# A change to a kernel

A Trainium2 kernel in raw Bass. Each change is traced through the code before it is run; then its result is given, and at the end why.

## The inputs

From the reference program:

~~~python
kernel_name = 'mk_gnn_resnorm_d4_gnn_r16_982e66'
~~~

The reference program's inputs, by name, type and shape:

~~~text
x: float32 [3125, 128]
src: int32 [103125]
dst: int32 [103125]
edge_type_3: int32 [103125]
L0_gnn_W: float32 [3, 128, 128]
L0_gnn_a_src: float32 [3, 128]
L0_gnn_a_dst: float32 [3, 128]
L0_gnn_b: float32 [3, 128]
L1_gnn_g_in: float32 [128]
L1_gnn_be_in: float32 [128]
L1_gnn_w1: float32 [128, 256]
L1_gnn_b1: float32 [256]
L1_gnn_g1: float32 [256]
L1_gnn_be1: float32 [256]
L1_gnn_w2: float32 [256, 128]
L1_gnn_b2: float32 [128]
L1_gnn_g2: float32 [128]
L1_gnn_be2: float32 [128]
L2_gnn_W: float32 [3, 128, 128]
L2_gnn_att_src: float32 [3, 4, 32]
L2_gnn_att_dst: float32 [3, 4, 32]
L2_gnn_bias: float32 [3, 128]
L2_gnn_rel_w: float32 [3]
L3_gnn_wq: float32 [128, 128]
L3_gnn_bq: float32 [128]
L3_gnn_wk: float32 [128, 128]
L3_gnn_bk: float32 [128]
L3_gnn_wv: float32 [128, 128]
L3_gnn_bv: float32 [128]
L3_gnn_wo: float32 [128, 128]
L3_gnn_bo: float32 [128]
L3_gnn_w1: float32 [128, 512]
L3_gnn_b1: float32 [512]
L3_gnn_w2: float32 [512, 128]
L3_gnn_b2: float32 [128]
L3_gnn_g1: float32 [128]
L3_gnn_be1: float32 [128]
L3_gnn_g2: float32 [128]
L3_gnn_be2: float32 [128]
~~~

## The kernel

This version passes the check below. Parts that the changes do not touch are left out, as marked.

~~~python
from contextlib import ExitStack
import concourse.bass as bass
from concourse import mybir
F32 = mybir.dt.float32
F16 = mybir.dt.float16
BF16 = mybir.dt.bfloat16
I32 = mybir.dt.int32
U32 = mybir.dt.uint32
ALU = mybir.AluOpType
ACT = mybir.ActivationFunctionType
AX = mybir.AxisListType
N = 3125
P = 125
NB = N // P
D = 128
PAD = 128
ROWS = 128
# ... lines 18 to 21 left out
DG = 5
# ... lines 23 to 28 left out
WIN = 2
STAGES = 3
EPS = 1e-5
ROUND = 12582912.0
class Chain:
    def __init__(self, eng, sem, base=0):
        self.eng, self.sem, self.n, self.base = eng, sem, 0, base
    def __call__(self, ins):
        self.n += 1
        ins.then_inc(self.sem, 1)
        self.eng.wait_ge(self.sem, self.base + self.n)
# ... lines 40 to 47 left out
def prepare(nc, K, S):
# ... lines 49 to 51 left out
    with ExitStack() as ctx:
        sb = lambda name, shape, dt: ctx.enter_context(nc.sbuf_tensor(name, shape, dt))
# ... lines 54 to 67 left out
        rows = sb("rows_of", [P, DG], U32)
# ... lines 69 to 76 left out
        wt = sb("wt", [D, 6, D], F32)
# ... lines 78 to 85 left out
        with nc.Block() as block:
# ... lines 87 to 134 left out
            def _(v):
# ... lines 136 to 208 left out
                for j in range(DG):
                    v.wait_ge(turned, 2 * WIN * (j + 1))
                    got = K.ps[0:P, j, 0:2 * WIN * P].rearrange("p (w k g) -> p w k g", w=WIN, k=2)
# ... lines 212 to 216 left out
            def _(act):
                act.wait_ge(made, 1)
                for tile in (K.stage[:].rearrange("p a r h d -> p (a r h d)"), K.total[:].rearrange("p a h d -> p (a h d)")):
                    tile = tile.rearrange("p (n w) -> p n w", w=320)
                    act.activation(tile, K.zeros[:, 0:320].unsqueeze(1).to_broadcast([ROWS, tile.shape[1], 320]), ACT.Copy)
                act.wait_ge(relw_ready, 1)
                act.activation(K.relw[:, 3:6], K.relw[:, 0:3], ACT.Exp).then_inc(relw_exp, 1)
# ... lines 224 to 250 left out
def count_edges(nc, K, S):
# ... lines 252 to 256 left out
    with ExitStack() as ctx:
        sb = lambda name, shape, dt: ctx.enter_context(nc.sbuf_tensor(name, shape, dt))
# ... lines 259 to 262 left out
        (hot, counted, taken, summed, stored, diag, wide_hot, wide_used, moved) = (
            S("count_" + n) for n in ("hot", "counted", "taken", "summed", "stored", "diag",
                                      "wide_hot", "wide_used", "moved"))
        with nc.Block() as block:
            @block.gpsimd
            def _(pool):
                with pool.Fori(0, NB) as i:
                    pool.wait_ge(moved, 5 * i + 7)
                    for own in [stage[0:P, bass.ds(i % STAGES, 1), r, bass.ds(i, 1), 0:P] for r in range(R)] + \
                            [total[0:P, bass.ds(i % 2, 1), bass.ds(i, 1), 0:P]]:
                        own = own.rearrange("p a h d -> p (a h) d")
                        pool.tensor_tensor(own, own, K.ident16[0:P, 0:P].unsqueeze(1), ALU.add).then_inc(diag, 1)
            @block.vector
            def _(v):
                wide = v.value_load(K.wide[0:1, 0:1], min_val=0, max_val=1)
# ... lines 278 to 305 left out
            def _(pe):
# ... lines 307 to 318 left out
                wide = pe.value_load(K.wide[0:1, 0:1], min_val=0, max_val=1)
# ... lines 320 to 331 left out
                with pe.Else():
                    pe.sem_inc(wide_used, 1)
                    def five_groups(i):
                        for s in range(OHS):
                            pe.wait_ge(taken, i * OHS + s + 1)
# ... lines 337 to 353 left out
            def _(act):
                act.sem_inc(taken, OHS)
# ... lines 356 to 366 left out
                with act.Fori(0, NB) as i:
                    act.wait_ge(stored, 64 * i + 64)
                    for b in range(P // DG):
                        act.wait_ge(counted, i * (P // DG) + b + 1 + OHS)
                        dst = stage[0:P, bass.ds(i % STAGES, 1), :, :, DG * b:DG * (b + 1)]
                        act.activation(dst.rearrange("p a r h d -> p (a r h) d"),
                                       K.ps[0:P, b % OHS, 0:GW].rearrange("p (x d) -> p x d", d=DG),
                                       ACT.Copy).then_inc(taken, 1)
# ... lines 375 to 378 left out
            def _(sp):
                sp.sem_inc(stored, 64 * STAGES)
                with sp.Fori(0, NB) as i:
                    sp.wait_ge(diag, 4 * i + 4)
                    sp.wait_ge(stored, 64 * i + 64 * STAGES)
                    for r in range(R):
                        sp.dma_start(K.counts[r, :, bass.ds(i, 1)].rearrange("p a h d -> p (a h d)"),
                                     stage[:, bass.ds(i % STAGES, 1), r].rearrange("p a h d -> p (a h d)")).then_inc(stored, 16)
                    sp.dma_start(K.counts_all[:, bass.ds(i, 1)].rearrange("p a h d -> p (a h d)"),
                                 total[:, bass.ds(i % 2, 1)].rearrange("p a h d -> p (a h d)")).then_inc(stored, 16)
                sp.wait_ge(stored, 64 * NB + 64 * STAGES)
@phase
def turn_to_columns(nc, K, S, tag, src, dst):
    turned = S(tag + "_turned")
    with nc.Block() as block:
        @block.tensor
        def _(pe):
            for k in range(NB):
                pe.transpose(K.ps[:, k // 4, (k % 4) * P:(k % 4 + 1) * P], src[0:P, k, 0:D],
                             K.ident[0:P, 0:P]).then_inc(turned, 1)
        def move(eng, bank):
            eng.wait_ge(turned, min(4 * bank + 4, NB))
            w = min(4 * P, N - 4 * P * bank)
            out, got = dst[:, 4 * P * bank:4 * P * bank + w], K.ps[:, bank, 0:w]
            return out, got
        @block.vector
        def _(v):
            for bank in range(0, 7, 2):
                out, got = move(v, bank)
                v.tensor_copy(out, got)
        @block.scalar
        def _(act):
# ... lines 411 to 436 stand in the diff
        sb = lambda name, shape, dt: ctx.enter_context(nc.sbuf_tensor(tag + name, shape, dt))
        st = sb("st", [D, 7, 6], F32)
        mv = sb("mv", [D, 2], F32)
        sc = sb("sc", [D, 2], F32)
        own, rstd, turned, filled_v, filled_a = (S(tag + "_" + n) for n in
                                                 ("own", "rstd", "turned", "filledv", "filleda"))
        with nc.Block() as block:
            def bank(eng, m):
                eng.wait_ge(turned, min(4 * m + 4, NB))
                w = min(500, N - 500 * m)
                return z[:, 500 * m:500 * m + w], K.ps[:, m, 0:w]
            if rows is not None:
                @block.tensor
                def _(pe):
                    for k in range(NB):
                        pe.transpose(K.ps[:, k // 4, (k % 4) * P:(k % 4 + 1) * P], rows[0:P, k, 0:D],
                                     K.ident[0:P, 0:P]).then_inc(turned, 1)
            @block.vector
            def _(v):
                link = Chain(v, own)
                for m in range(7):
                    if rows is not None and m % 2 == 0:
                        dst, got = bank(v, m)
                        v.tensor_scalar(dst, got, 1.0 if bias is None else bias, None,
                                        ALU.mult if bias is None else ALU.add).then_inc(filled_v, 1)
# ... lines 462 to 480 left out
            def _(act):
                if rows is not None:
                    for m in range(1, 7, 2):
                        dst, got = bank(act, m)
                        act.activation(dst, got, ACT.Identity, bias=0.0 if bias is None else bias).then_inc(filled_a, 1)
                act.wait_ge(own, 3)
                act.activation(mv[:, 1:2], mv[:, 1:2], ACT.Sqrt).then_inc(rstd, 1)
                act.wait_ge(own, 5 + (g is not None) + (b is not None))
                act.activation(out[:, 1700:N], z[:, 1700:N], ACT.Relu if relu else ACT.Identity,
                               bias=sc[:, 1:2], scale=sc[:, 0:1])
@phase
def rows_norm(nc, K, S, tag, x, cols=None, dst=None, store=None):
    PIECES = ((0, 12), (12, 20), (20, NB))
    by_act = lambda k: k < 16 or k == 24
    with ExitStack() as ctx:
        sb = lambda name, shape, dt: ctx.enter_context(nc.sbuf_tensor(tag + name, shape, dt))
# ... lines 497 to 499 left out
        summed, own, known, rstd, scaled, by_a, by_v, turned, stored = (S(tag + "_" + n) for n in (
# ... lines 501 to 504 left out
        with nc.Block() as block:
# ... lines 506 to 523 left out
            def _(v):
# ... lines 525 to 536 left out
                def scale(p):
# ... lines 538 to 557 left out
            def _(act):
                for p, (k0, k1) in enumerate(PIECES):
# ... lines 560 to 562 left out
                    for k in range(k0, k1):
                        if by_act(k):
                            act.activation(x[:, k], read(k), ACT.Identity, bias=shift[:, k:k + 1],
                                           scale=mv[:, k, 1:2]).then_inc(by_a, 1)
# ... lines 567 to 571 left out
            if store is not None:
                @block.sync
                def _(sp):
                    rows = store.rearrange("(b p) f -> p b f", p=P)
                    for k0, k1 in PIECES:
                        sp.wait_ge(by_a, done_a(k1))
                        sp.wait_ge(by_v, k1 - done_a(k1))
                        for h in (slice(0, 112), slice(112, P)):
                            sp.dma_start(rows[h, k0:k1], x[h, k0:k1]).then_inc(stored, 16)
                    sp.wait_ge(stored, 32 * len(PIECES))
class Scores:
    def __init__(self, sb, S, H, F, hx, rooms):
        self.H, self.F, self.W, self.sign, self.hx = H, F, D + 2 * H, 1.0 if H == 1 else -1.0, hx
        self.rooms = rooms
        self.val = sb("val", [P, rooms, 5, H, 2, F], F32)
        self.gmax = sb("gmax", [P, 2, H + 1], F32)
        self.piece = sb("piece", [P, 5], F32)
# ... lines 589 to 597 left out
        self.parts = self.mv[:, :, 0:4 * H * F].rearrange("p b (h c f) -> p b h c f", h=H, c=2)
# ... lines 599 to 628 left out
    def high(self, act, q):
        s = slice(5 * q, 5 * q + 5)
        act.wait_ge(self.vals_ready, 4 * q + 4)
        act.activation(self.parts[:, s, :, 0], self.val[:, q % self.rooms].rearrange("p b h a f -> p b h (a f)"),
                       ACT.Copy).then_inc(self.part, 1)
    def factors(self, v, link):
        H, F, FH, hx, u, val, thr, gmax = self.H, self.F, D // self.H, self.hx, self.u, self.val, self.thr, self.gmax
        for q in range(5):
            v.wait_ge(self.projv, 5 * q + 5)
            ins = v.tensor_reduce(self.piece[:, q:q + 1], hx[:, 5 * q:5 * q + 5, 0:D], AX.XY, ALU.max,
                                  apply_absolute_value=True)
# ... lines 640 to 663 left out
        val = self.val[:, q % self.rooms]
# ... lines 665 to 671 left out
    def low(self, v, q):
        s = slice(5 * q, 5 * q + 5)
        v.wait_ge(self.part, q + 1)
        v.tensor_tensor(self.parts[:, s, :, 1], self.val[:, q % self.rooms].rearrange("p b h a f -> p b h (a f)"),
                        self.parts[:, s, :, 0], ALU.subtract).then_inc(self.ready, 1)
@phase
def layer_one(nc, K, S, tag, k, counts, z, degree=False):
    F, AHEAD = D + 2, 3
    VALUES_AFTER, LOW_AFTER = {1: 2, 6: 3, 11: 4}, {3: 1, 8: 2, 13: 3, 18: 4}
    HIGH_AFTER = {1: 1, 3: 2, 7: 3, 12: 4}
    with ExitStack() as ctx:
        sb = lambda name, shape, dt: ctx.enter_context(nc.sbuf_tensor(tag + name, shape, dt))
        hx = sb("hx", [P, NB, D + 8], F32)
        Q = Scores(sb, lambda n: S(tag + "_" + n), 1, F, hx, 5)
        ad = sb("ad", [P, NB, PAD], F32)
        ct = sb("ct", [ROWS, 5, 5, 5, PAD], F16)
# ... lines 688 to 692 left out
        landed = [S(f"{tag}_landed{c}") for c in range(5)]
        (padded, mready, turns, below, masked, used, full, half, drained, root) = (S(tag + "_" + n) for n in (
            "padded", "mready", "turns", "below", "masked", "used", "full", "half", "drained", "root"))
# ... lines 696 to 700 left out
        with nc.Block() as block:
            @block.gpsimd
            def _(pool):
                pool.memset(ad[:, :, P:PAD], 0.0).then_inc(padded, 1)
                pool.wait_ge(Q.mx, 2)
                pool.partition_all_reduce(Q.gmax[:, 1], Q.gmax[:, 0], P, bass.bass_isa.ReduceOp.max).then_inc(Q.mxr, 1)
            @block.sync
            def _(sp):
                for c in range(5):
                    sp.dma_start(ct[:, c], counts[:, 0:5, 5 * c:5 * c + 5]).then_inc(landed[c], 16)
                with sp.Fori(1, 5) as g:
                    first = sp.snap(5 * g)
                    ready_first(sp, first)
                    for c in range(5):
                        sp.wait_ge(used, 25 * g + 5 * c + 5)
                        sp.dma_start(ct[:, c], counts[:, bass.ds(first, 5), 5 * c:5 * c + 5]).then_inc(landed[c], 16)
# ... lines 717 to 822 left out
            def _(pe):
                Q.project(pe, K, k, P, K.wext[:, k, D + 1:D + 2].to_broadcast([D, P]))
                pe.sem_inc(used, 25)
                def turn(g, first):
# ... lines 827 to 851 left out
def layer_heads(nc, K, S, tag, k, counts, r):
    H, F, AHEAD = 4, 33, 3
# ... lines 854 to 856 left out
    with ExitStack() as ctx:
        sb = lambda name, shape, dt: ctx.enter_context(nc.sbuf_tensor(tag + name, shape, dt))
        hx = sb("hx", [P, NB, D + 8], F32)
        num = hx[:].rearrange("p b f -> p (b f)")[:, 0:NB * HF].rearrange("p (b h f) -> p b h f", b=NB, h=H)
        Q = Scores(sb, lambda n: S(tag + "_" + n), H, F, hx, 2)
        ct = sb("ct", [ROWS, 5, 5, 5, PAD], F16)
# ... lines 863 to 868 left out
        landed = [S(f"{tag}_landed{c}") for c in range(5)]
        (padded, adst, ad_landed, masked, used, full, scaled, drained, mready, turns) = (
            S(tag + "_" + n) for n in ("padded", "adst", "ad_landed", "masked", "used", "full", "scaled", "drained",
                                       "mready", "turns"))
        with nc.Block() as block:
            @block.gpsimd
            def _(pool):
                pool.memset(adr[:, :, P:PAD], 0.0).then_inc(padded, 1)
                pool.wait_ge(Q.mx, 2)
                pool.partition_all_reduce(Q.gmax[:, 1], Q.gmax[:, 0], P, bass.bass_isa.ReduceOp.max).then_inc(Q.mxr, 1)
            @block.sync
            def _(sp):
# ... lines 881 to 890 left out
                with sp.Fori(1, 5) as g:
                    slot, first = sp.snap(g % 2), sp.snap(5 * g)
                    made, had = sp.snap(25 * g + 1), sp.snap(16 * g + 16)
# ... lines 894 to 903 left out
            def _(act):
                def turn(g, first=False):
                    act.wait_ge(ad_landed, 16 * g + 32)
                    for s in range(NB):
                        act.wait_ge(masked, 25 * g + s + 1)
                        act.sem_inc(turns, 1)
                        for n, h in enumerate(by_act(s)):
                            act.activation(msk[:, s % 5, n], ad[:, bass.ds(g % 2, 1), h]
                                           .rearrange("p a (b d) -> p (a b) d", d=PAD),
                                           ACT.Sigmoid, bias=Q.thr[:, 1, s, h:h + 1],
                                           scale=-STEEP).then_inc(mready, 1)
                        if first and s < 2:
                            Q.high(act, s + 3)
                Q.move_and_exp(act, K, adr)
                for q in range(3):
                    Q.high(act, q)
                turn(0, True)
                with act.Fori(1, 5) as g:
                    turn(g)
            @block.vector
            def _(v):
# ... lines 925 to 940 left out
                def low(q):
                    s = slice(5 * q, 5 * q + 5)
                    Q.low(v, q)
                    for p in range(2):
                        if p == 1:
                            v.wait_ge(Q.ready, 3 * q + 1)
                        v.tensor_scalar(Q.mv[:, s, (4 + p) * HF:(5 + p) * HF].rearrange("p b (h f) -> p b h f", h=H),
                                        Q.parts[:, s, :, p].rearrange("p b h (a f) -> p b h a f", a=2)[:, :, :, 1],
                                        -1.0, None, ALU.mult).then_inc(Q.ready, 1)
# ... lines 950 to 966 left out
                if r == 0:
                    bias = K.rows[0:P, 0:D]
# ... lines 969 to 1006 left out
            def _(pe):
                Q.project(pe, K, k, H, K.wext[:, k, D + H:D + 2 * H])
                pe.sem_inc(used, 25)
                def turn(g, first):
                    for s in range(NB):
                        if s % 5 == 0:
                            pe.wait_ge(landed[s // 5], 16 * g + 16)
                            if first:
                                pe.wait_ge(Q.ready, 3 * (s // 5) + 3)
                        pe.wait_ge(masked, 25 * g + s + 6)
                        vs = Q.mv[:, s]
                        for b in range(5):
                            if s == 0:
                                if first:
                                    pe.wait_ge(Q.adt, b + 1)
                                pe.wait_ge(drained, 5 * g + b + 1)
# ... lines 1023 to 1029 left out
                            for p in range(2):
                                ins = pe.matmul(K.ps[:, b, 0:2 * HF].rearrange("p (h a f) -> p h a f", h=H, a=2)[:, :, 1],
                                                ct[0:P, s // 5, b, s % 5],
                                                vs[:, (4 + p) * HF:(5 + p) * HF].rearrange("p (h f) -> p h f", h=H),
                                                start=False, stop=False, skip_group_check=True)
                            if s == NB - 1 and b < 4:
                                ins.then_inc(full, 1)
                        ins.then_inc(used, 1)
# ... lines 1038 to 1126 stand in the diff
    EXP_AT = 18
    LINKS = 6
    with ExitStack() as ctx:
        sb = lambda name, shape, dt: ctx.enter_context(nc.sbuf_tensor(tag + name, shape, dt))
        cT = sb("cT", [128, 5, 5, PAD], F16)
        cnt = sb("cnt", [P, 5], F32)
        kl = sb("kl", [P, 5, D], F32)
        pr = sb("pr", [P, 2, H * H * DH], F32)
        s = sb("s", [P, 5, H, H], F32)
# ... lines 1136 to 1155 stand in the diff
                            if j == 0:
                                pe.wait_ge(landed[g], 16 * c + 16)
                            pe.wait_ge(moved, 25 * c + (n - 3 if n >= 3 else -1) + 26)
                            for b in range(5):
                                ins = pe.transpose(T16[:, 5 + n % 3, b * PAD:b * PAD + P], ct[0:P, g, b, j],
                                                   K.ident16[0:P, 0:P])
                            ins.then_inc(turned, 1)
                        if n >= LAG:
# ... lines 1164 to 1169 stand in the diff
                                for p in range(2):
                                    ins = pe.matmul(K.ps[:, j, 0:W], cT[0:P, t % 5, b], parts[:, 5 * g + b, p],
# ... lines 1172 to 1177 stand in the diff
                    act.wait_ge(turned, 25 * c + n + 26)
                    act.wait_ge(used, 25 * c + n + 1)
                    act.activation(cT[:, n % 5, :, 0:P], T16[:, 5 + n % 3, 0:5 * PAD]
                                   .rearrange("p (b s) -> p b s", s=PAD)[:, :, 0:P], ACT.Copy).then_inc(moved, 1)
                def exponentials(c):
                    act.wait_ge(centred, c + 1)
                    act.activation(s[:], s[:], ACT.Exp).then_inc(exped, 1)
# ... lines 1185 to 1190 stand in the diff
                        move(c + 1, n)
                    exponentials(c)
                    for n in range(EXP_AT, 25):
                        move(c + 1, n)
                exponentials(4)
            @block.vector
            def _(v):
# ... lines 1198 to 1203 stand in the diff
                        .rearrange("p a (h d) -> p (a h) d", h=H)
                    v.wait_ge(used, 25 * c + 30)
                    for b in range(5):
                        v.tensor_scalar(cnt[:, b:b + 1], K.ps[0:P, b, D:W], -1.0, 1.0, ALU.add, ALU.max)
                        v.scalar_tensor_tensor(kl[:, b], K.ps[0:P, b, 0:D], span,
                                               qkv[:, bass.ds(5 * c + b, 1), D:2 * D].rearrange("p a f -> p (a f)"),
                                               ALU.mult, ALU.subtract).then_inc(drained, 1)
                    v.wait_ge(drained, 5 * c + 10)
                    link(v.reciprocal(cnt[:], cnt[:]))
                    link(v.tensor_tensor(kl[:], kl[:], cnt[:].unsqueeze(2).to_broadcast([P, 5, D]), ALU.mult))
                    for b in range(6):
                        if b < 5:
                            v.wait_ge(red, 10 * c + b + 1)
                            v.tensor_tensor(pr[:, b % 2].rearrange("p (h g d) -> p h g d", h=H, g=H),
                                            heads(0, b).unsqueeze(2).to_broadcast([P, H, H, DH]),
                                            kl[:, b].rearrange("p (g d) -> p g d", g=H).unsqueeze(1)
                                            .to_broadcast([P, H, H, DH]), ALU.mult).then_inc(mult, 1)
                        if b > 0:
                            v.wait_ge(mult, 10 * c + b)
                            v.tensor_reduce(s[:, b - 1], pr[:, (b - 1) % 2].rearrange("p (h g d) -> p h g d", h=H, g=H),
                                            AX.X, ALU.add).then_inc(red, 1)
                    v.wait_ge(red, 10 * c + 5 + 2)
                    link(v.tensor_reduce(m[:], s[:], AX.X, ALU.max))
                    v.tensor_tensor(s[:], s[:], m[:].unsqueeze(3).to_broadcast([P, 5, H, H]),
                                    ALU.subtract).then_inc(centred, 1)
# ... lines 1229 to 1232 left out
                    for b in range(6):
                        if b < 5:
                            v.wait_ge(red, 10 * c + b + 6)
                            v.tensor_tensor(pr[:, b % 2].rearrange("p (h d g) -> p h d g", h=H, d=DH),
# ... lines 1237 to 1239 left out
                                            .to_broadcast([P, H, DH, H]), ALU.mult).then_inc(mult, 1)
                        if b > 0:
                            v.wait_ge(mult, 10 * c + 5 + b)
                            v.tensor_reduce(att[:, bass.ds(5 * c + b - 1, 1)].rearrange("p a (h d) -> p (a h) d", h=H),
                                            pr[:, (b - 1) % 2].rearrange("p (h d g) -> p h d g", h=H, d=DH),
                                            AX.X, ALU.add).then_inc(red, 1)
                    assert link.n == LINKS
@phase
def linear_columns(nc, K, S, tag, outs):
    done, taken_a, taken_v = S(tag + "_done"), S(tag + "_takena"), S(tag + "_takenv")
    steps = [(o, m) for o in outs for m in range(7)]
    on_act = [o[3] is not None or (o[4] is None and m % 2 == 1) for o, m in steps]
    with nc.Block() as block:
        @block.tensor
        def _(pe):
            for n, ((dst, terms, bias, func, add), m) in enumerate(steps):
                if n >= 8:
                    a = on_act[n - 8]
                    pe.wait_ge(taken_a if a else taken_v, sum(x == a for x in on_act[:n - 7]))
                w = min(500, N - 500 * m)
                for i, (wt, src) in enumerate(terms):
                    ins = pe.matmul(K.ps[:, n % 8, 0:w], wt, src[:, 500 * m:500 * m + w], start=(i == 0),
                                    stop=(i == len(terms) - 1))
                ins.then_inc(done, 1)
        @block.scalar
        def _(act):
            for n, ((dst, terms, bias, func, add), m) in enumerate(steps):
                if on_act[n]:
                    w = min(500, N - 500 * m)
                    act.wait_ge(done, n + 1)
                    act.activation(dst[:, 500 * m:500 * m + w], K.ps[:, n % 8, 0:w], func or ACT.Identity,
                                   bias=bias).then_inc(taken_a, 1)
        @block.vector
        def _(v):
            for n, ((dst, terms, bias, func, add), m) in enumerate(steps):
                if not on_act[n]:
                    w = min(500, N - 500 * m)
                    s = slice(500 * m, 500 * m + w)
                    v.wait_ge(done, n + 1)
                    if add is None:
                        v.tensor_scalar(dst[:, s], K.ps[:, n % 8, 0:w], bias, None, ALU.add).then_inc(taken_v, 1)
# ... lines 1281 to 1307 stand in the diff
COLS = [("a", 6), ("att", 6), ("b0", 3), ("g_in", 1), ("be_in", 1), ("b1", 2), ("g1", 2), ("be1", 2), ("b2", 1),
        ("g2", 1), ("be2", 1), ("bo", 1), ("fb1", 4), ("fb2", 1), ("fg1", 1), ("fbe1", 1), ("fg2", 1), ("fbe2", 1)]
COL, NCOL = {}, 0
for _name, _n in COLS:
    COL[_name] = NCOL
    NCOL += _n
ROW_RELW = 3 * D
ROW_QKV = 3 * D + 3
NROW = ROW_QKV + 3 * D
class Names:
    pass
def build(nc, args, out):
    K = Names()
    K.src_in, K.dst_in, K.typ_in = (args[n] for n in ("src", "dst", "typ"))
    K.x_in, K.w_in, K.cols_in, K.rows_in = (args[n] for n in ("x_in", "w_in", "cols_in", "rows_in"))
    K.w1_in, K.w2_in, K.wq_in, K.wk_in = (args[n] for n in ("w1_in", "w2_in", "wq_in", "wk_in"))
    K.wv_in, K.wo_in, K.fw1_in, K.fw2_in = (args[n] for n in ("wv_in", "wo_in", "fw1_in", "fw2_in"))
    with ExitStack() as ctx:
        sb = lambda name, shape, dt: ctx.enter_context(nc.sbuf_tensor(name, shape, dt))
        S = lambda name: ctx.enter_context(nc.semaphore(name))
        col = lambda name, i=0: K.cols[:, COL[name] + i:COL[name] + i + 1]
        K.ps = ctx.enter_context(nc.psum_tensor("ps", [128, 8, 512], F32))
        K.counts = nc.dram_tensor("counts", [R, ROWS, NB, NB, PAD], F16)
        K.counts_all = nc.dram_tensor("counts_all", [ROWS, NB, NB, PAD], F16)
        K.edge_keys = nc.dram_tensor("edge_keys", [2 * E], F32)
        K.ad_rows = nc.dram_tensor("ad_rows", [4, NB, PAD], F32)
        K.x = sb("x", [P, NB, D], F32)
        K.zT = sb("zT", [D, N], F32)
        K.wext = sb("wext", [D, 6, D + 8], F32)
        K.cols = sb("cols", [D, NCOL], F32)
        K.rows = sb("rows", [128, NROW], F32)
        K.relw = sb("relw", [128, 6], F32)
        K.w1 = sb("w1", [D, 2, D], F32)
        K.w2 = sb("w2", [D, 2, D], F32)
        K.wqkv = sb("wqkv", [D, 3 * D], F32)
        K.wo = sb("wo", [D, D], F32)
        K.fw1 = sb("fw1", [D, 4, D], F32)
        K.fw2 = sb("fw2", [D, 4, D], F32)
        K.ident = sb("ident", [128, 128], F32)
        K.ident16 = sb("ident16", [128, 128], F16)
        K.zeros = sb("zeros", [ROWS, 512], BF16)
        K.dinv = sb("dinv", [P, NB], F32)
        K.dinv2 = sb("dinv2", [P, NB], F32)
        with nc.cleanup_on_exit():
            with ExitStack() as c2:
                sb2 = lambda name, shape, dt: c2.enter_context(nc.sbuf_tensor(name, shape, dt))
                K.keys = sb2("keys", [P, NCH, 2], F32)
                K.group_base = sb2("group_base", [P, NG], F32)
                K.iota_col = sb2("iota_col", [P, GE], F16)
                K.iota_pair = sb2("iota_pair", [P, PAD, WIN], F16)
                K.window_lo = sb2("window_lo", [P, NG, WIN], F16)
                K.window_col = sb2("window_col", [P, NG, WIN], F32)
                K.wide = sb2("wide", [1, 1], I32)
                K.stage = sb2("stage", [ROWS, STAGES, R, NB, PAD], F16)
                K.total = sb2("total", [ROWS, 2, NB, PAD], F16)
                prepare(nc, K)
                count_edges(nc, K)
        turn_to_columns(nc, K, "t0", K.x, K.zT)
        for l in range(3):
            tag = f"g{l}"
            with nc.cleanup_on_exit(), nc.sbuf_tensor(tag + "z", [P, NB, D], F32) as z:
                layer_one(nc, K, tag, l, K.counts_all, z, degree=(l == 0))
# ... lines 1370 to 1378 stand in the diff
            parts = sb2("parts1", [P, NB, 2, D], F16)
            span = sb2("span1", [P, 1], F32)
            ct = sb2("ct1", [ROWS, 5, 5, 5, PAD], F16)
# ... lines 1382 to 1399 stand in the diff
            tag = f"r{r}"
            with nc.cleanup_on_exit():
                layer_heads(nc, K, tag, 3 + r, K.counts[r], r)
        rows_norm(nc, K, "ln2", K.x, dst=K.zT)
        with ExitStack() as c2:
            sb2 = lambda name, shape, dt: c2.enter_context(nc.sbuf_tensor(name, shape, dt))
            att = sb2("att3", [P, NB, D], F32)
# ... lines 1407 to 1422 stand in the diff
                aT = sb3("aT", [D, N], F32)
                hid = sb3("hid", [D, 4, N], F32)
                turn_to_columns(nc, K, "t6", att, aT)
                linear_columns(nc, K, "l4", [(K.zT, [(wo[:], aT)], col("bo"), None, K.zT)])
                batch_norm(nc, K, "b4", K.zT, K.zT, col("fg1"), col("fbe1"))
                linear_columns(nc, K, "l5", [(hid[:, j], [(fw1[:, j], K.zT)], col("fb1", j), ACT.Gelu, None)
                                                for j in range(4)])
# ... lines 1430 to 1445 stand in the diff
    from concourse import mybir as _mybir
    from concourse.bass_utils import run_bass_kernel_spmd as _run
    nc = _bacc.Bacc("TRN2", target_bir_lowering=False, num_devices=1)
    arrays, args = {}, {}
    def give(name, a):
        a = _np.ascontiguousarray(a)
        arrays["in_" + name] = a
        args[name] = nc.dram_tensor("in_" + name, a.shape, _mybir.dt.from_np(a.dtype), kind="ExternalInput").ap()
    i = {k: _np.asarray(v) for k, v in inputs.items()}
    for name, key in (("src", "src"), ("dst", "dst"), ("typ", "edge_type_3")):
# ... lines 1456 to 1474 left out
~~~

## The check

Each version is built for the chip and then run in the instruction-level simulator with its race detector on. The run must end, and the outputs must be finite and agree with the reference within bounds. A version can fail by a data race, a semaphore race, a deadlock, NaN or inf, wrong values, a read of memory that it has not written, or a refusal by the build. The simulator fills memory that was never written with NaN and refuses most reads of bytes that still belong to an earlier tile.

## Change 1, to the kernel above

~~~diff
--- before.py
+++ after.py
@@ -411,26 +411,6 @@
             for bank in range(1, 7, 2):
                 out, got = move(act, bank)
                 act.activation(out, got, ACT.Copy)
-@phase
-def turn_to_rows(nc, K, S, tag, src, dst, residual=None):
-    turned = S(tag + "_turned")
-    with nc.Block() as block:
-        @block.tensor
-        def _(pe):
-            for k in range(NB):
-                pe.transpose(K.ps[0:P, k // 4, (k % 4) * D:(k % 4 + 1) * D], src[:, k * P:(k + 1) * P],
-                             K.ident[:]).then_inc(turned, 1)
-        @block.vector
-        def _(v):
-            for bank in range(7):
-                v.wait_ge(turned, min(4 * bank + 4, NB))
-                n = min(4, NB - 4 * bank)
-                out = dst[0:P, 4 * bank:4 * bank + n, 0:D]
-                got = K.ps[0:P, bank, 0:n * D].rearrange("p (b f) -> p b f", f=D)
-                if residual is None:
-                    v.tensor_copy(out, got)
-                else:
-                    v.tensor_tensor(out, got, residual[0:P, 4 * bank:4 * bank + n, 0:D], ALU.add)
 @phase
 def batch_norm(nc, K, S, tag, z, out, g=None, b=None, relu=False, rows=None, bias=None):
     with ExitStack() as ctx:
@@ -1038,89 +1018,132 @@
                 turn(0, True)
                 with pe.Fori(1, 5) as g:
                     turn(g, False)
+class Split:
+    def __init__(self, sb, S, tag, val, parts, span):
+        self.val, self.parts, self.span = val, parts, span
+        self.piece = sb(tag + "piece", [P, 5], F32)
+        self.m = sb(tag + "m", [P, 2], F32)
+        self.factor = sb(tag + "factor", [P, 1], F32)
+        self.own, self.greatest, self.known, self.scaling, self.part, self.ready = (S(tag + "_" + n) for n in (
+            "own", "greatest", "known", "scaling", "part", "ready"))
+    def greatest_of(self, v, q):
+        return v.tensor_reduce(self.piece[:, q:q + 1], self.val[:, 5 * q:5 * q + 5], AX.XY, ALU.max,
+                               apply_absolute_value=True)
+    def factors(self, v, link):
+        m, factor = self.m, self.factor
+        v.tensor_reduce(m[:, 0:1], self.piece[:], AX.X, ALU.max).then_inc(self.greatest, 1)
+        v.wait_ge(self.known, 1)
+        link(v.tensor_scalar(m[:, 1:2], m[:, 1:2], TINY, None, ALU.max))
+        link(v.reciprocal(factor[:], m[:, 1:2]))
+        v.tensor_scalar(factor[:], factor[:], TOP, None, ALU.mult).then_inc(self.scaling, 1)
+        v.tensor_scalar(self.span, m[:, 1:2], 1.0 / TOP, None, ALU.mult).then_inc(self.scaling, 1)
+    def over_partitions(self, pool):
+        pool.wait_ge(self.greatest, 1)
+        pool.partition_all_reduce(self.m[:, 1:2], self.m[:, 0:1], P, bass.bass_isa.ReduceOp.max).then_inc(self.known, 1)
+    def high(self, act, q):
+        s = slice(5 * q, 5 * q + 5)
+        act.wait_ge(self.scaling, 1)
+        act.activation(self.parts[:, s, 0, 0:D], self.val[:, s], ACT.Copy, scale=self.factor[:]).then_inc(self.part, 1)
+    def low(self, v, q):
+        s = slice(5 * q, 5 * q + 5)
+        v.wait_ge(self.scaling, 2)
+        v.wait_ge(self.part, q + 1)
+        v.scalar_tensor_tensor(self.parts[:, s, 1, 0:D], self.val[:, s], self.factor[:], self.parts[:, s, 0, 0:D],
+                               ALU.mult, ALU.subtract).then_inc(self.ready, 1)
 @phase
-def split_parts(nc, K, S, tag, val, parts, span, first, scale=None):
-    ready, part, rest, own, greatest, known, scaling = (S(tag + "_" + n) for n in (
-        "ready", "part", "rest", "own", "greatest", "known", "scaling"))
+def gather_rows(nc, K, S, tag, ct, parts, span, rows, terms=None):
+    made, taken, used, full, drained = (S(tag + "_" + n) for n in ("made", "taken", "used", "full", "drained"))
+    landed = [S(f"{tag}_landed{c}") for c in range(5)]
     with ExitStack() as ctx:
-        m = ctx.enter_context(nc.sbuf_tensor(tag + "m", [P, 2], F32))
-        factor = ctx.enter_context(nc.sbuf_tensor(tag + "factor", [P, 1], F32))
+        sb = lambda name, shape, dt: ctx.enter_context(nc.sbuf_tensor(name, shape, dt))
+        Q = Split(sb, S, tag, rows, parts, span)
         with nc.Block() as block:
             @block.sync
             def _(sp):
-                for dst, src, landed in first:
-                    sp.dma_start(dst, src).then_inc(landed, 16)
+                for c in range(5):
+                    sp.dma_start(ct[:, c], K.counts_all[:, 0:5, 5 * c:5 * c + 5]).then_inc(landed[c], 16)
+                with sp.Fori(1, 5) as g:
+                    for c in range(5):
+                        sp.wait_ge(used, 5 * g + c + 1)
+                        sp.dma_start(ct[:, c], K.counts_all[:, bass.ds(5 * g, 5), 5 * c:5 * c + 5]).then_inc(landed[c], 16)
+            @block.gpsimd
+            def _(pool):
+                Q.over_partitions(pool)
+            @block.scalar
+            def _(act):
+                for q in range(5):
+                    Q.high(act, q)
+            @block.tensor
+            def _(pe):
+                if terms is None:
+                    for k in range(NB):
+                        pe.transpose(K.ps[0:P, k // 4, (k % 4) * D:(k % 4 + 1) * D], K.zT[:, k * P:(k + 1) * P],
+                                     K.ident[:]).then_inc(made, 1)
+                else:
+                    for b in range(NB):
+                        if b >= 8:
+                            pe.wait_ge(taken, b - 7)
+                        for i, (src, wt) in enumerate(terms):
+                            ins = pe.matmul(K.ps[0:P, b % 8, 0:D], src[:, P * b:P * b + P], wt, start=(i == 0),
+                                            stop=(i == len(terms) - 1))
+                        ins.then_inc(made, 1)
+                pe.sem_inc(used, 5)
+                def turn(g, first):
+                    for s in range(NB):
+                        if s % 5 == 0:
+                            pe.wait_ge(landed[s // 5], 16 * g + 16)
+                            if first:
+                                pe.wait_ge(Q.ready, s // 5 + 1)
+                        for b in range(5):
+                            if s == 0:
+                                pe.wait_ge(drained, 5 * g + b + 1)
+                            for p in range(2):
+                                ins = pe.matmul(K.ps[:, b, 0:D], ct[0:P, s // 5, b, s % 5], parts[:, s, p],
+                                                start=(s == 0 and p == 0), stop=(s == NB - 1 and p == 1))
+                            if s == NB - 1 and b < 4:
+                                ins.then_inc(full, 1)
+                        if s % 5 == 4:
+                            ins.then_inc(used, 1)
+                turn(0, True)
+                with pe.Fori(1, 5) as g:
+                    turn(g, False)
             @block.vector
             def _(v):
-                link = Chain(v, own)
-                if scale is not None:
-                    link(v.tensor_tensor(val, val, scale[:].unsqueeze(2).to_broadcast([P, NB, D]), ALU.mult))
-                v.tensor_reduce(m[:, 0:1], val, AX.XY, ALU.max, apply_absolute_value=True).then_inc(greatest, 1)
-                v.wait_ge(known, 1)
-                link(v.tensor_scalar(m[:, 1:2], m[:, 1:2], TINY, None, ALU.max))
-                link(v.reciprocal(factor[:], m[:, 1:2]))
-                v.tensor_scalar(factor[:], factor[:], TOP, None, ALU.mult).then_inc(scaling, 1)
-                v.tensor_scalar(span, m[:, 1:2], 1.0 / TOP, None, ALU.mult)
+                link = Chain(v, Q.own)
+                v.sem_inc(drained, 5)
+                if terms is None:
+                    for bank in range(7):
+                        b0, b1 = 4 * bank, min(4 * bank + 4, NB)
+                        v.wait_ge(made, b1)
+                        v.tensor_tensor(rows[:, b0:b1], K.ps[0:P, bank, 0:(b1 - b0) * D].rearrange("p (b f) -> p b f", f=D),
+                                        K.dinv[:, b0:b1].unsqueeze(2).to_broadcast([P, b1 - b0, D]), ALU.mult
+                                        ).then_inc(taken, b1 - b0)
+                        if bank in (2, 3, 4, 5):
+                            v.wait_ge(taken, 5 * (bank - 1))
+                            Q.greatest_of(v, bank - 2)
+                else:
+                    for b in range(NB):
+                        v.wait_ge(made, b + 1)
+                        v.tensor_scalar(rows[:, b], K.ps[0:P, b % 8, 0:D], K.dinv[:, b:b + 1], None, ALU.mult
+                                        ).then_inc(taken, 1)
+                        if b % 5 == 1 and b > 5:
+                            v.wait_ge(taken, b // 5 * 5)
+                            Q.greatest_of(v, b // 5 - 1)
+                v.wait_ge(taken, NB)
+                link(Q.greatest_of(v, 4))
+                Q.factors(v, link)
                 for q in range(5):
-                    s = slice(5 * q, 5 * q + 5)
-                    v.wait_ge(scaling, 1)
-                    v.wait_ge(part, q + 1)
-                    v.scalar_tensor_tensor(val[:, s], val[:, s], factor[:], parts[:, s, 0, 0:D], ALU.mult,
-                                           ALU.subtract).then_inc(rest, 1)
-            @block.gpsimd
-            def _(pool):
-                pool.wait_ge(greatest, 1)
-                pool.partition_all_reduce(m[:, 1:2], m[:, 0:1], P, bass.bass_isa.ReduceOp.max).then_inc(known, 1)
-            @block.scalar
-            def _(act):
-                act.wait_ge(scaling, 1)
-                for q in range(5):
-                    s = slice(5 * q, 5 * q + 5)
-                    act.activation(parts[:, s, 0, 0:D], val[:, s], ACT.Copy, scale=factor[:]).then_inc(part, 1)
-                for q in range(5):
-                    s = slice(5 * q, 5 * q + 5)
-                    act.wait_ge(rest, q + 1)
-                    act.activation(parts[:, s, 1, 0:D], val[:, s], ACT.Copy)
+                    Q.low(v, q)
+                with v.Fori(0, 5) as g:
+                    for b in range(5):
+                        if b < 4:
+                            v.wait_ge(full, 4 * g + b + 1)
+                        else:
+                            v.wait_ge(used, 5 * g + 10)
+                        v.tensor_scalar(rows[:, bass.ds(5 * g + b, 1)].rearrange("p a f -> p (a f)"), K.ps[0:P, b, 0:D],
+                                        K.dinv[:, bass.ds(5 * g + b, 1)], span, ALU.mult, ALU.mult).then_inc(drained, 1)
 @phase
-def gather_in(nc, K, S, tag, ct, landed, parts, span, dst):
-    used, full, drained = S(tag + "_used"), S(tag + "_full"), S(tag + "_drained")
-    with nc.Block() as block:
-        @block.sync
-        def _(sp):
-            with sp.Fori(1, 5) as g:
-                for c in range(5):
-                    sp.wait_ge(used, 5 * g + c + 1)
-                    sp.dma_start(ct[:, c], K.counts_all[:, bass.ds(5 * g, 5), 5 * c:5 * c + 5]).then_inc(landed[c], 16)
-        @block.tensor
-        def _(pe):
-            pe.sem_inc(used, 5)
-            with pe.Fori(0, 5) as g:
-                for s in range(NB):
-                    if s % 5 == 0:
-                        pe.wait_ge(landed[s // 5], 16 * g + 16)
-                    for b in range(5):
-                        if s == 0:
-                            pe.wait_ge(drained, 5 * g + b + 1)
-                        for p in range(2):
-                            ins = pe.matmul(K.ps[:, b, 0:D], ct[0:P, s // 5, b, s % 5], parts[:, s, p],
-                                            start=(s == 0 and p == 0), stop=(s == NB - 1 and p == 1))
-                        if s == NB - 1 and b < 4:
-                            ins.then_inc(full, 1)
-                    if s % 5 == 4:
-                        ins.then_inc(used, 1)
-        @block.vector
-        def _(v):
-            v.sem_inc(drained, 5)
-            with v.Fori(0, 5) as g:
-                for b in range(5):
-                    if b < 4:
-                        v.wait_ge(full, 4 * g + b + 1)
-                    else:
-                        v.wait_ge(used, 5 * g + 10)
-                    v.tensor_scalar(dst[:, bass.ds(5 * g + b, 1)].rearrange("p a f -> p (a f)"), K.ps[0:P, b, 0:D],
-                                    K.dinv[:, bass.ds(5 * g + b, 1)], span, ALU.mult, ALU.mult).then_inc(drained, 1)
-@phase
-def attend_to_keys(nc, K, S, tag, ct, landed, parts, span, qkv, att):
+def attend_to_keys(nc, K, S, tag, ct, parts, span, qkv, att):
     W = D + 1
     H, DH = 8, 16
     LAG = 2
@@ -1136,20 +1159,37 @@
         m = sb("m", [P, 5, H], F32)
         (turned, moved, used, drained, cleared, own, mult, red, centred, exped, turns) = (S(tag + "_" + n) for n in (
             "turned", "moved", "used", "drained", "cleared", "own", "mult", "red", "centred", "exped", "turns"))
+        made, taken, unit = (S(tag + "_" + n) for n in ("made", "taken", "unit"))
+        landed = [S(f"{tag}_landed{g}") for g in range(5)]
+        Q = Split(sb, S, tag + "q", qkv[:, :, D:2 * D], parts, span)
         T16 = K.ps[:].bitcast(F16)
         with nc.Block() as block:
             @block.sync
             def _(sp):
+                for g in range(5):
+                    sp.dma_start(ct[:, g], K.counts_all[:, 5 * g:5 * g + 5, 0:5]).then_inc(landed[g], 16)
                 with sp.Fori(1, 5) as c:
                     for g in range(5):
                         sp.wait_ge(turned, 25 * c + 5 * g + 5)
                         sp.dma_start(ct[:, g], K.counts_all[:, 5 * g:5 * g + 5, bass.ds(5 * c, 5)]).then_inc(landed[g], 16)
+            @block.gpsimd
+            def _(pool):
+                pool.memset(parts[:, :, 0, D:D + 1], 1.0).then_inc(unit, 1)
+                pool.memset(parts[:, :, 1, D:D + 1], 0.0).then_inc(unit, 1)
+                Q.over_partitions(pool)
             @block.tensor
             def _(pe):
+                for b in range(NB):
+                    if b >= 8:
+                        pe.wait_ge(taken, b - 7)
+                    pe.matmul(K.ps[0:P, b % 8, 0:3 * D], K.zT[:, P * b:P * b + P], K.wqkv[:], start=True, stop=True
+                              ).then_inc(made, 1)
                 pe.wait_ge(cleared, 1)
+                pe.wait_ge(unit, 2)
+                pe.wait_ge(taken, NB)
                 pe.sem_inc(used, 5)
                 pe.sem_inc(turned, 25)
-                with pe.Fori(0, 5) as c:
+                def turn(c, first):
                     for n in range(25 + LAG):
                         if n < 25:
                             g, j = n // 5, n % 5
@@ -1164,6 +1204,8 @@
                             t = n - LAG
                             g, j = t // 5, t % 5
                             pe.wait_ge(moved, 25 * c + t + 26)
+                            if first and j == 0:
+                                pe.wait_ge(Q.ready, g + 1)
                             if t < 5:
                                 pe.wait_ge(drained, 5 * c + t + 1)
                             for b in range(5):
@@ -1172,6 +1214,9 @@
                                                     start=(g == 0 and b == 0 and p == 0),
                                                     stop=(g == 4 and b == 4 and p == 1))
                             ins.then_inc(used, 1)
+                turn(0, True)
+                with pe.Fori(1, 5) as c:
+                    turn(c, False)
             @block.scalar
             def _(act):
                 def move(c, n):
@@ -1185,6 +1230,8 @@
                 act.wait_ge(cleared, 1)
                 act.sem_inc(moved, 25)
                 for n in range(25):
+                    if n in (1, 3, 6, 11, 16):
+                        Q.high(act, (1, 3, 6, 11, 16).index(n))
                     move(0, n)
                 with act.Fori(0, 4) as c:
                     for n in range(EXP_AT):
@@ -1198,6 +1245,19 @@
                 v.memset(cT[:], 0.0).then_inc(cleared, 1)
                 v.sem_inc(drained, 5)
                 v.sem_inc(red, 2)
+                head = Chain(v, Q.own)
+                bias = K.rows[0:P, ROW_QKV:NROW]
+                for b in range(NB):
+                    v.wait_ge(made, b + 1)
+                    v.tensor_tensor(qkv[:, b], K.ps[0:P, b % 8, 0:3 * D], bias, ALU.add).then_inc(taken, 1)
+                    if b % 5 == 1 and b > 5:
+                        v.wait_ge(taken, b // 5 * 5)
+                        Q.greatest_of(v, b // 5 - 1)
+                v.wait_ge(taken, NB)
+                head(Q.greatest_of(v, 4))
+                Q.factors(v, head)
+                for q in range(5):
+                    Q.low(v, q)
                 with v.Fori(0, 5) as c:
                     link = Chain(v, own, LINKS * c)
                     heads = lambda first, b: qkv[:, bass.ds(5 * c + b, 1), first:first + D] \
@@ -1281,27 +1341,6 @@
                     else:
                         v.scalar_tensor_tensor(dst[:, s], K.ps[:, n % 8, 0:w], bias, add[:, s], ALU.add,
                                                ALU.add).then_inc(taken_v, 1)
-@phase
-def linear_rows(nc, K, S, tag, terms, W, dst, bias=None):
-    done, taken = S(tag + "_done"), S(tag + "_taken")
-    with nc.Block() as block:
-        @block.tensor
-        def _(pe):
-            for b in range(NB):
-                if b >= 8:
-                    pe.wait_ge(taken, b - 7)
-                for i, (src, wt) in enumerate(terms):
-                    ins = pe.matmul(K.ps[0:P, b % 8, 0:W], src[:, P * b:P * b + P], wt, start=(i == 0),
-                                    stop=(i == len(terms) - 1))
-                ins.then_inc(done, 1)
-        @block.vector
-        def _(v):
-            for b in range(NB):
-                v.wait_ge(done, b + 1)
-                if bias is None:
-                    v.tensor_copy(dst[:, b, 0:W], K.ps[0:P, b % 8, 0:W]).then_inc(taken, 1)
-                else:
-                    v.tensor_tensor(dst[:, b, 0:W], K.ps[0:P, b % 8, 0:W], bias, ALU.add).then_inc(taken, 1)
 STEEP = 1.0e8
 TOP = 16384.0
 TINY = 1e-30
@@ -1370,9 +1409,6 @@
                 batch_norm(nc, K, tag + "b", K.zT, K.zT, relu=True, rows=z, bias=col("b0", l))
         with nc.cleanup_on_exit():
             rows_norm(nc, K, "ln0", K.x, cols=K.zT, dst=K.zT)
-        def counts_by_destination(tag, ct):
-            landed = [nc.alloc_semaphore(f"{tag}_landed{c}") for c in range(5)]
-            return landed, [(ct[:, c], K.counts_all[:, 0:5, 5 * c:5 * c + 5], landed[c]) for c in range(5)]
         with nc.cleanup_on_exit(), ExitStack() as c2:
             sb2 = lambda name, shape, dt: c2.enter_context(nc.sbuf_tensor(name, shape, dt))
             z = sb2("z1", [P, NB, D], F32)
@@ -1382,18 +1418,12 @@
             wide = sb2("wide1", [D, 2, N], F32)
             w1, w2 = K.w1, K.w2
             batch_norm(nc, K, "b1", K.zT, K.zT, col("g_in"), col("be_in"))
-            turn_to_rows(nc, K, "r1", K.zT, z)
-            landed, first = counts_by_destination("c1", ct)
-            split_parts(nc, K, "p1", z[:], parts, span[:], first, scale=K.dinv)
-            gather_in(nc, K, "c1", ct, landed, parts, span[:], z)
+            gather_rows(nc, K, "c1", ct, parts, span[:], z[:])
             turn_to_columns(nc, K, "t2", z, K.zT)
             linear_columns(nc, K, "l1", [(wide[:, j], [(w1[:, j], K.zT)], col("b1", j), None, None) for j in range(2)])
             for j in range(2):
                 batch_norm(nc, K, f"b2{j}", wide[:, j], wide[:, j], col("g1", j), col("be1", j), relu=True)
-            linear_rows(nc, K, "l2", [(wide[:, j], w2[:, j]) for j in range(2)], D, z)
-            landed, first = counts_by_destination("c2", ct)
-            split_parts(nc, K, "p2", z[:], parts, span[:], first, scale=K.dinv)
-            gather_in(nc, K, "c2", ct, landed, parts, span[:], z)
+            gather_rows(nc, K, "c2", ct, parts, span[:], z[:], [(wide[:, j], w2[:, j]) for j in range(2)])
             batch_norm(nc, K, "b3", K.zT, K.zT, col("g2"), col("be2"), relu=True, rows=z, bias=col("b2"))
             rows_norm(nc, K, "ln1", K.x, cols=K.zT, dst=K.zT)
         for r in range(R):
@@ -1407,16 +1437,10 @@
             with ExitStack() as c3:
                 sb3 = lambda name, shape, dt: c3.enter_context(nc.sbuf_tensor(name, shape, dt))
                 qkv = sb3("qkv", [P, NB, 3 * D], F32)
-                ks = sb3("ks", [P, NB, D], F32)
-                linear_rows(nc, K, "l3", [(K.zT, K.wqkv[:])], 3 * D, qkv, K.rows[0:P, ROW_QKV:NROW])
-                with nc.sbuf_tensor("parts3", [P, NB, 2, D + 1], F16) as parts, \
-                        nc.sbuf_tensor("span3", [P, 1], F32) as span:
-                    with nc.sbuf_tensor("ct3", [ROWS, 5, 5, 5, PAD], F16) as ct:
-                        landed = [nc.alloc_semaphore(f"c3_landed{g}") for g in range(5)]
-                        first = [(ct[:, g], K.counts_all[:, 5 * g:5 * g + 5, 0:5], landed[g]) for g in range(5)]
-                        key_values(nc, K, qkv, ks, parts)
-                        split_parts(nc, K, "p3", ks[:], parts, span[:], first)
-                        attend_to_keys(nc, K, "c3", ct, landed, parts, span[:], qkv, att)
+                parts = sb3("parts3", [P, NB, 2, D + 1], F16)
+                span = sb3("span3", [P, 1], F32)
+                ct = sb3("ct3", [ROWS, 5, 5, 5, PAD], F16)
+                attend_to_keys(nc, K, "c3", ct, parts, span[:], qkv, att)
             with ExitStack() as c3:
                 sb3 = lambda name, shape, dt: c3.enter_context(nc.sbuf_tensor(name, shape, dt))
                 wo, fw1, fw2 = K.wo, K.fw1, K.fw2
@@ -1430,16 +1454,6 @@
                 linear_columns(nc, K, "l6", [(K.zT, [(fw2[:, j], hid[:, j]) for j in range(4)], col("fb2"), None, K.zT)])
                 batch_norm(nc, K, "b5", K.zT, K.zT, col("fg2"), col("fbe2"))
                 rows_norm(nc, K, "ln3", K.x, cols=K.zT, store=out)
-@phase
-def key_values(nc, K, S, qkv, ks, parts):
-    with nc.Block() as block:
-        @block.vector
-        def _(v):
-            v.tensor_copy(ks[:, :, 0:D], qkv[:, :, D:2 * D])
-        @block.gpsimd
-        def _(pool):
-            pool.memset(parts[:, :, 0, D:D + 1], 1.0)
-            pool.memset(parts[:, :, 1, D:D + 1], 0.0)
 def kernel(**inputs):
     import numpy as _np
     import concourse.bacc as _bacc
~~~

### Trace

1. The diff in order.
 - `turn_to_rows` goes; its transposes move into `gather_rows`.
 - `Split` is new: tiles `piece`, `m`, `factor`; semaphores `own, greatest, known, scaling, part, ready`.
 - `gather_rows` replaces `split_parts` and `gather_in`: PSUM banks 0-7 for products, 0-4 for sums; semaphores `made, taken, used, full, drained, landed0..4`.
 - `attend_to_keys` takes in the ct loads, the unit column, the qkv product and the split. Turn 0 of PE becomes Python, and ACT gets `Q.high` between moves.
 - `linear_rows`, `counts_by_destination`, `key_values` and the tile `ks` go; `build` calls the new phases.

2. Names. In `gather_rows` the Split gives `c1piece` and `c1_own`, which clash with none of `c1_made ... c1_drained`. In attend the tag is `c3q`, so `c3q_own` is distinct from `c3_own`. `ks` frees 25·128·4 = 12800 bytes per partition; `piece` adds 20 bytes. Space shrinks in attend and barely grows in gather. This closes.

3. `gather_rows`, `terms is None`. PE writes block k into bank k//4. Vector waits `made >= b1` (4, 8, ..., 25), so every write of a bank is complete before its read. The `tensor_tensor` has one PSUM input, and `dinv` comes from SBUF, which is legal. The increment is `b1 - b0`: 4 six times, then 1, giving 25. Bank 2 waits `taken >= 5`, met only at 8, when rows 0-7 are in; piece 0 needs rows 0-4. Bank 3 waits 10, met at 12, and needs 5-9. Bank 4 waits 15, met at 16, for 10-14. Bank 5 waits 20, for 15-19. Piece 4 waits 25. All reads are covered.

4. Is an increment of 4 on a compute instruction legal? The Trainium skill's overview page says compute semaphores go by 1, in its key constraints, and the printed passing code attaches only 1 or 16 to instructions, while `sem_inc` carries 5, 25 or 192. Whether the builder refuses 4 is not shown. The addition itself gives the right totals. It remains a residual risk, not a finding.

5. `terms` given. Block b goes to bank b%8, and PE waits `taken >= b-7`; b=8 waits 1 and b=24 waits 17, so the bank's previous block has been read. Vector calls `greatest_of` at b = 6, 11, 16, 21 after waits 5, 10, 15, 20, for pieces 0, 1, 2, 3. Piece 4 follows `taken >= 25`. This closes.

6. Does `Split.factors` read settled data? The reduce over `piece` follows `link(greatest_of(4))`; pieces 0-3 carry no increment, but the VectorE queue is strict FIFO by the PSUM page and piece 4's completion is waited on, and the other pieces came many instructions earlier. `greatest` reaches 1, pool reduces `m[:,0:1]` into `m[:,1:2]`, `known` reaches 1. The clamp and reciprocal are chained. `factor` is rescaled with `scaling` 1, `span` with 2. ACT `high` waits 1 and needs only `factor`. `low` waits 2, which also covers `span` for the later drains. Two increments from one in-order queue; nothing reads `factor` before its own.

7. `low` writes fp16 `parts[:, s, 1, 0:D]` as val·factor minus the high half. Earlier the same fp32 result was stored and then cast by ACT. Inputs are F32 and F16 in SBUF, both starting at partition 0. The value is unchanged and `val` is now preserved.

8. PSUM between the product and turn 0 of gather. `drained` is 5 at once, so its wait does not guard banks 0-4. But at s=0 PE first waits `Q.ready >= 1`; vector issues `low(0)` only after `taken >= NB`, so every PSUM read has completed. At s=5 `ready` 2 is required, at s=20 it is 5. Parts are complete for each group, since `low(q)` itself waited `part >= q+1`.

9. Turn counts. Turn 0 gives `full` 4 and `used` 5+5 = 10; vector at g=0 waits `full` 1..4 and `used` 10. Turn 4 gives 20 and 30, against waits 20 and 5·4+10 = 30. `drained` for g=1, b=0 needs 6: the starting 5 plus one drain. SP at g=1, c=0 waits `used` 6, the end of s=4, before overwriting `ct[:,0]`; c=4 at g=4 waits 25, the value after turn 3. `landed` reaches 80, and each DMA's 16 is waited for separately. The drain into `rows` starts after `full`, after PE saw `ready` 5, so `high` and `low` have finished reading `rows`.

10. Attend, the product. Output is [125, 384] fp32 = 1536 bytes, inside a 2 KiB bank. PE waits `taken` before reusing banks and `taken >= 25` before any transpose into banks 5-7 or matmul into 0-4. `unit` 2 covers pool's memsets of column D, disjoint from columns 0:D. `cleared` still precedes cT use.

11. Could ACT, PE and vector lock each other in turn 0? PE issues transposes n=0,1,2 with `moved` at 25. ACT move(0) needs `turned` 26 and `used` 1, with `used` at 5. ACT then runs `high(0)` before move(1), needing `scaling` 1, which depends only on the product and pool. PE at n=2 wants `moved` 26 and `ready` 1: both are reachable.
 - `high(1)` stands before move 3; moves 0-2 need `turned` 28, issued before t=0's matmul. PE wants `ready` 2 at t=5, n=7.
 - `high(2)` stands before move 6; move 5 needs `used` 6, that is t=0. PE wants `ready` 3 at t=10.
 - `high(3)` stands after move 10, which needs `used` 11, so t=5 with `ready` 2. PE wants 4 at t=15.
 - `high(4)` follows move 15, `used` 16, t=10 with `ready` 3. PE wants 5 at t=20.
 - Vector sits in `low(q)` meanwhile; PE's `drained` waits at c=0 are 1..5, already present. No cycle.

12. Remaining attend counts. `turned` starts at 25; SP at c=1, g=0 waits 30, the five transposes of `ct[:,0]`. `moved` for n=3 is 26, as before. Vector enters its loop at `used` 30: 5 plus 25. It reads `qkv` after `taken >= 25`, and nothing overwrites the key columns. Initial `ct` slices `[5g:5g+5, 0:5]` equal the removed ones and `landed[g]` 16 guards them.

13. The phase wrapper is in omitted lines; `landed` now comes from `S` just as it does in `layer_one`, and every increment on it is consumed by PE before the phase ends.

14. No certain fault turned up. The riskiest new access is PE's write to banks 0-4 in turn 0 of `gather_rows`, where `drained` is already satisfied; `pe.wait_ge(Q.ready, s // 5 + 1)` closes it. The increment of 4 is the leftover doubt. The forecast is a pass.

Verdict before the run: it passes the check (chance of passing: 86 in 100).

### Result

The version passed the check. It also gave the right result on a Trainium2 chip.

## Why change 1 passed

A near version deadlocked:

~~~text
DeadlockException: Deadlock detected!
simulate(): machine quiescent with 36 timeline(s) still parked — deadlock:
  core 0 I-28048: parked on SemWait { wait: SyncWait { sync_type: semaphore, id: 113, ant_name: Some("c3_drained"), wait_mode: sem_ge_imm, wait_value: Some(1), wait_reg: None }, receive_overhead_ns: 29 }
  core 0 I-28996: parked on SemWait { wait: SyncWait { sync_type: semaphore, id: 110, ant_name: Some("c3_turned"), wait_mode: sem_ge_imm, wait_value: Some(29), wait_reg: N
~~~

From that version to this one:

~~~diff
--- before.py
+++ after.py
@@ -1244,4 +1244,6 @@
             def _(v):
                 v.memset(cT[:], 0.0).then_inc(cleared, 1)
+                v.sem_inc(drained, 5)
+                v.sem_inc(red, 2)
                 head = Chain(v, Q.own)
                 bias = K.rows[0:P, ROW_QKV:NROW]
@@ -1257,6 +1259,4 @@
                 for q in range(5):
                     Q.low(v, q)
-                v.sem_inc(drained, 5)
-                v.sem_inc(red, 2)
                 with v.Fori(0, 5) as c:
                     link = Chain(v, own, LINKS * c)
~~~

The most fragile place is the prologue of `attend_to_keys`, where the split now runs inside PE's turn 0. PE reaches t=0 at n=2 and waits `drained` >= 1. Vector meanwhile sits in `Q.low(v, q)`, which needs `part` from ACT, and ACT puts each `Q.high` between moves that need PE. `v.sem_inc(drained, 5)` stands before the product and `Q.low`, so PE's waits 1..5 are met without Vector leaving the split.

The near version gave `drained` only after all five `low` calls. The message shows `c3_drained` parked at 1 and `c3_turned` at 29. PE had issued transposes n=0..2, so `turned` was 28; move(3) needs 0+3+26 = 29, and transpose n=3 follows the blocked matmuls of t=0. By the code ACT had run `high(0)` and `high(1)`, so `part` was 2 and `low(2)` likely waited for 3; that entry is not in the printed part. `high(2)` comes only before move(6). The initial credit stood after the waits that depend on it, which closes the cycle. The early `red` credit is not needed to break it: its first reader comes after `low`. The rule comes from the code; the message confirms the two waits. Before the change, the split was a phase of its own that ended before attend began.

The trace in hindsight. The forecast was right. Step 11 decided it: "PE's `drained` waits at c=0 are 1..5, already present".
Step 4 is false in "`sem_inc` carries 5, 25 or 192": printed calls also carry 1 (`wide_used`) and 2 (`red`). Its doubt is settled: an increment of 4 built, simulated and ran right on the chip, although the overview page speaks of 1.
Step 11 is incomplete, not wrong, in tying moves 5, 10 and 15 only to `used`: their `turned` waits 31, 36 and 41 need t=2, 7 and 12 issued, which still need only `ready` 1, 2 and 3.
Step 6 overstates in "the other pieces came many instructions earlier": with `terms is None` only bank 6's `tensor_tensor` stands between piece 3 and piece 4, and otherwise three block instructions do. What the code gives there is vector's own queue order and the wait on piece 4.
Step 13 left the phase wrapper to omitted lines. The other sums recount correctly.

To carry over. When a separate phase is merged into another's first turn, check that every initial semaphore credit is given before the giving engine enters waits that depend, through the other engines, on that credit's consumer. Follow both `turned` and `used` style waits through that first turn.
